# A change to a kernel

A Trainium2 kernel in raw Bass. Each change is traced through the code before it is run; then its result is given, and at the end why.

## The inputs

From the reference program:

~~~python
kernel_name = 'mk_gps_d1_gnn_r16_8e442d'
~~~

The reference program's inputs, by name, type and shape:

~~~text
x: float32 [3125, 256]
src: int32 [50000]
dst: int32 [50000]
edge_type_3: int32 [50000]
L0_gnn_conv_w: float32 [3, 3, 256, 256]
L0_gnn_gru_wih: float32 [3, 768, 256]
L0_gnn_gru_whh: float32 [3, 768, 256]
L0_gnn_gru_bih: float32 [3, 768]
L0_gnn_gru_bhh: float32 [3, 768]
L0_gnn_ln_gamma: float32 [256]
L0_gnn_ln_beta: float32 [256]
L0_mix_Wqkv: float32 [768, 256]
L0_mix_bqkv: float32 [768]
L0_mix_Wproj: float32 [256, 256]
L0_mix_bproj: float32 [256]
L0_mix_temperature: float32 [1, 8, 1, 1]
L0_ffn_Wg: float32 [256, 8]
L0_ffn_bg: float32 [8]
L0_ffn_W1: float32 [8, 256, 1024]
L0_ffn_b1: float32 [8, 1024]
L0_ffn_W2: float32 [8, 1024, 256]
L0_ffn_b2: float32 [8, 256]
~~~

## The kernel

This version passes the check below. Parts that the changes do not touch are left out, as marked.

~~~python
import concourse.bass as bass
from concourse import mybir
from contextlib import ExitStack
F32 = mybir.dt.float32
F16 = mybir.dt.float16
BF16 = mybir.dt.bfloat16
I16 = mybir.dt.int16
I32 = mybir.dt.int32
ALU = mybir.AluOpType
ACT = mybir.ActivationFunctionType
AX = mybir.AxisListType
N, C, E = 3125, 256, 50000
STEPS, TYPES = 3, 3
P = 128
KC = C // P
PT = 112
TILES = 28
NP = PT * TILES
GW = 4 * PT
GROUPS = NP // GW
LAST = N - PT * (TILES - 1)
# ... lines 22 to 39 left out
HEADS, HD = 8, 32
ND = HD // 2 + 1
FEAT = ND * HD + HD + 1
FCH = (FEAT + P - 1) // P
FP = FCH * P
VD = HD + 1
SC = float(HD) ** 0.25
# ... lines 47 to 50 left out
def counted(eng, sem, base):
    count = [0]
    def step(ins):
        count[0] += 1
        ins.then_inc(sem, 1)
        eng.wait_ge(sem, base + count[0])
        return count[0]
    return step
def scoped(nc, ctx):
    mine = []
    def sem(name):
        mine.append(nc.alloc_semaphore(name))
        return mine[-1]
# ... lines 64 to 68 left out
def gps_layer_kernel(nc, A):
    def sb(name, shape, dt=F32):
        return nc.alloc_sbuf_tensor(name, shape, dt)
    sem = nc.alloc_semaphore
# ... lines 73 to 77 left out
    sums = nc.dram_tensor("h_sums", [NP, C], F32).ap()
# ... lines 79 to 82 left out
    ident = sb("ident", [P, P])
    ones = sb("ones", [1, 512])
# ... lines 85 to 94 left out
    with nc.Block() as block:
        @block.gpsimd
        def _(e):
            e.memset(ident[:, :], 0.0).then_inc(s_z, 1)
            e.wait_ge(s_z, 1)
            e.affine_select(out=ident[:, :], in_=ident[:, :], compare_op=ALU.not_equal, fill=1.0,
                            base=0, pattern=[[-1, P]], channel_multiplier=1).then_inc(s_c, 1)
            e.memset(ones[:, :], 1.0).then_inc(s_c, 1)
            e.iota(iota_d[:, :], [[1, DT]], base=0, channel_multiplier=0).then_inc(s_c, 1)
        @block.vector
        def _(e):
            e.wait_ge(s_c, 3)
            for t in range(TYPES):
                e.tensor_scalar(iota_keys[:, t * DT:(t + 1) * DT], iota_d[:, :], TYPEKEY * t, None, ALU.add).then_inc(cdve, 1)
            e.wait_ge(cdve, 3)
    edge_tables(nc, A, ones, keys, bases, idx0, idx1, tab)
    with nc.sbuf_tensor("acc_mix", [PT, TILES, C], F32) as acc:
        with nc.sbuf_tensor("xnT", [P, KC, NP], F32) as xnT:
# ... lines 113 to 116 left out
    with nc.sbuf_tensor("acc", [PT, TILES, C], F32) as acc:
        gnn_out(nc, A, acc, acc_rows, sums)
        ffn(nc, A, acc, ident, ones, slots_in, slots_out, out)
def edge_tables(nc, A, ones, keys, bases, idx0, idx1, tab):
    with ExitStack() as ctx:
        sem = scoped(nc, ctx)
        def sb(name, shape, dt=F32):
            return ctx.enter_context(nc.sbuf_tensor(name, shape, dt))
        def ps(name, shape):
            return ctx.enter_context(nc.psum_tensor(name, shape, F32))
# ... lines 127 to 133 left out
        low, high, span = (sb(f"e_{n}", [1, NB]) for n in ("low", "high", "span"))
# ... lines 135 to 143 left out
        with nc.Block() as block:
# ... lines 145 to 155 left out
            def _(e):
                e.memset(anti[:, :], 0.0).then_inc(e_io, 1)
                e.wait_ge(e_io, 1)
                e.affine_select(out=anti[:, :], in_=anti[:, :], compare_op=ALU.not_equal, fill=1.0,
                                base=1 - P, pattern=[[1, P]], channel_multiplier=1).then_inc(e_io, 1)
# ... lines 161 to 223 left out
def normalise(nc, tag, acc, xnT, ident, load=None, rows=None, cols=None, keep=None):
    with ExitStack() as ctx:
        sem = scoped(nc, ctx)
# ... lines 227 to 231 left out
        xr = ctx.enter_context(nc.sbuf_tensor(f"{tag}_xr", [PT, 2, C], F32))
        pt = [ctx.enter_context(nc.psum_tensor(f"{tag}_pt{i}", [P, KC, 256], F32)) for i in range(2)]
        n_z, n_in, n_d, n_v, n_s, n_x, n_t, n_c, n_o, n_g, n_l, n_b = (sem(f"norm_{tag}_{n}") for n in (
            "zeroed", "loaded", "dve", "var", "std", "rows", "turned", "copied", "stored", "high", "low", "stats"))
        with nc.Block() as block:
            @block.vector
            def _(e):
# ... lines 239 to 241 left out
                with e.Fori(0, TILES) as i:
                    e.bn_stats(stats[:, bass.ds(i, 1), :].rearrange("p a c -> p (a c)"), acc[:, bass.ds(i, 1), :].rearrange("p a c -> p (a c)")).then_inc(n_b, 1)
# ... lines 244 to 249 left out
                e.sem_inc(n_v, 1)
                e.wait_ge(n_s, 1)
                step(e.reciprocal(rstd[:, :], std[:, :]))
                with e.Fori(0, TILES // 2) as pair:
                    i = pair * 2
                    for b in range(2):
# ... lines 256 to 258 left out
                        e.tensor_scalar(xr[:, b, :], acc[:, bass.ds(i + b, 1), :].rearrange("p a c -> p (a c)"),
                                        mv[:, bass.ds(i + b, 1), 0], rstd[:, bass.ds(i + b, 1)],
                                        ALU.subtract, ALU.mult).then_inc(n_x, 1)
                        if rows is not None:
                            e.wait_ge(n_g, i + b + 1)
                            e.tensor_tensor(gm[:, bass.ds(i + b, 1), C:2 * C].rearrange("p a c -> p (a c)"), xr[:, b, :],
                                            gm[:, bass.ds(i + b, 1), 0:C].rearrange("p a c -> p (a c)"), ALU.subtract).then_inc(n_l, 1)
            @block.scalar
            def _(e):
                e.wait_ge(n_v, 1)
                e.activation(std[:, :], rstd[:, :], ACT.Sqrt).then_inc(n_s, 1)
                if keep is not None:
                    e.sem_inc(n_g, 2)
                with e.Fori(0, TILES // 2) as pair:
                    i = pair * 2
                    for b in range(2):
                        e.wait_ge(n_x, i + b + 1)
                        if rows is not None:
                            e.activation(gm[:, bass.ds(i + b, 1), 0:C].rearrange("p a c -> p (a c)"), xr[:, b, :], ACT.Copy).then_inc(n_g, 1)
                        if keep is not None:
                            e.activation(keep[:, bass.ds(i + b, 1), :].rearrange("p a c -> p (a c)"), xr[:, b, :], ACT.Copy).then_inc(n_g, 1)
                        e.wait_ge(n_t, i + b + 3)
                        e.activation(xnT[:, :, bass.ds((i + b) * PT, PT)], pt[b][:, :, 0:PT], ACT.Copy).then_inc(n_c, 1)
            @block.tensor
            def _(e):
                e.sem_inc(n_c, 2)
                e.sem_inc(n_t, 2)
                with e.Fori(0, TILES // 2) as pair:
                    i = pair * 2
                    for b in range(2):
                        e.wait_ge(n_x, i + b + 1)
                        e.wait_ge(n_c, i + b + 1)
                        for k in range(KC):
                            last = e.transpose(pt[b][:, k, 0:PT], xr[:, b, k * P:(k + 1) * P], ident[0:PT, 0:PT])
                        last.then_inc(n_t, 1)
            @block.sync
            def _(e):
                if load is not None:
                    n = PT * (TILES - 1)
                    e.dma_start(acc[:, 0:TILES - 1, :], load[0:n, :].rearrange("(i p) c -> p i c", p=PT)).then_inc(n_in, 16)
                    e.wait_ge(n_z, 1)
                    e.dma_start(acc[0:LAST, TILES - 1, :], load[n:N, :]).then_inc(n_in, 16)
                    e.wait_ge(n_l, TILES)
                    e.dma_start(rows.rearrange("(i p) c -> p i c", p=PT), gm[:, :, :]).then_inc(n_o, 16)
                    e.wait_ge(n_c, TILES + 2)
                    e.dma_start(cols, xnT[:, :, :]).then_inc(n_o, 16)
                    e.wait_ge(n_o, 32)
def mix(nc, A, acc, xnT, ident, ones):
    with ExitStack() as ctx:
        m_parts = ctx.enter_context(nc.sbuf_tensor("moments", [P, HEADS * FCH, 3, VD], BF16))
        qT = [ctx.enter_context(nc.sbuf_tensor(f"q_cols{i}", [P, KC, NP], F16)) for i in range(2)]
        mix_moments(nc, A, xnT, ident, ones, m_parts, qT)
        yo = ctx.enter_context(nc.sbuf_tensor("mix_y", [PT, TILES, C], F32))
        mix_queries(nc, ident, m_parts, qT, yo)
        mix_project(nc, A, acc, ident, ones, yo)
def mix_moments(nc, A, xnT, ident, ones, m_parts, qT):
    with ExitStack() as ctx:
        sem = scoped(nc, ctx)
        def sb(name, shape, dt=F32):
# ... lines 318 to 509 stand in the diff
                step(e.tensor_tensor(M[:, :, :], M[:, :, :], m_parts[:, :, 0, :], ALU.subtract))
                step(e.tensor_copy(m_parts[:, :, 1, :], M[:, :, :]))
                step(e.tensor_tensor(m_parts[:, :, 2, :], M[:, :, :], m_parts[:, :, 1, :], ALU.subtract))
def mix_queries(nc, ident, m_parts, qT, yo):
    with ExitStack() as ctx:
        sem = scoped(nc, ctx)
        def sb(name, shape, dt=F32):
            return ctx.enter_context(nc.sbuf_tensor(f"mq_{name}", shape, dt))
        def ps(name, shape):
            return ctx.enter_context(nc.psum_tensor(f"mq_{name}", shape, F32))
        HPC = P // HD
        wrap = sb("wrap", [P, HPC, HD + HD // 2])
        sel = sb("sel", [P, HPC, FP], F16)
        rep = sb("rep", [P, HPC, P], F16)
        ones_row = sb("ones_row", [1, GW], F16)
        one_rows = sb("one_rows", [1, P], F16)
        a = [sb(f"a{b}", [P, GW]) for b in range(2)]
        F = [sb(f"F{c}", [P, GW]) for c in range(FCH)]
        zero = sb("zero", [1, P], F16)
        zero_y = sb("zero_y", [1, 4 * 3 * VD], F16)
        Fh = [[sb(f"Fh{b}{c}", [P, GW], F16) for c in range(FCH)] for b in range(2)]
        Fl = [[sb(f"Fl{b}{c}", [P, GW], F16) for c in range(FCH)] for b in range(2)]
        yr = sb("yr", [PT, 4, 1])
        ysum = sb("ysum", [PT, 4, VD])
        pa = ps("pa", [P, GW])
        pb = [ps(f"pb{c}", [P, GW]) for c in range(FCH)]
        py = [ps(f"py{b}", [PT, 4, 3, VD]) for b in range(2)]
        S = {n: sem(f"mq_{n}") for n in ("set", "ready", "a", "a_out", "b", "feat", "f_hi", "f_lo", "f_lo_pool", "y", "recip", "y_out")}
        TURNS = GROUPS * HEADS
        ON_POOL = (0, 1, 3)
        ON_DVE = [c for c in range(FCH) if c not in ON_POOL]
        def rows(c):
            return 2 * HD if c == FCH - 1 else P
        def turns(body, lead):
            def run(e):
                if lead:
                    lead(e, 0, 0)
                with e.Fori(0, TURNS // 2 - 1) as p:
                    for b in range(2):
                        body(e, p * 2 + b, b, True)
                body(e, TURNS - 2, 0, True)
                body(e, TURNS - 1, 1, False)
            return run
        with nc.Block() as block:
            @block.vector
            def _(e):
                step = counted(e, S["set"], 0)
                for hh in range(HPC):
                    step(e.tensor_copy(wrap[:, hh, 0:HD], ident[:, hh * HD:(hh + 1) * HD]))
                    step(e.tensor_copy(wrap[:, hh, HD:HD + HD // 2], ident[:, hh * HD:hh * HD + HD // 2]))
                step(e.memset(sel[:, :, :], 0.0))
                w4 = wrap[:, :, :].ap
                win = bass.AP(wrap[:, :, :].tensor, wrap[:, :, :].offset, [list(w4[0]), [HD + HD // 2, HPC], [1, ND], [1, HD]])
# ... lines 563 to 574 left out
                e.sem_inc(S["ready"], 1)
                e.sem_inc(S["f_lo"], len(ON_DVE))
                e.sem_inc(S["feat"], FCH + 1)
                e.sem_inc(S["y_out"], 2)
                def low(e, w, b, c):
                    e.wait_ge(S["f_hi"], w * FCH + c + 1 + FCH)
                    e.wait_ge(S["y"], w + 1)
                    e.tensor_tensor(Fl[b][c][0:rows(c), :], F[c][0:rows(c), :], Fh[b][c][0:rows(c), :], ALU.subtract).then_inc(S["f_lo"], 1)
                def features(e, w, b):
                    e.wait_ge(S["a_out"], w + 2)
                    for c in range(FCH):
                        u = w * FCH + c
                        e.wait_ge(S["b"], u + 1)
                        e.wait_ge(S["f_hi"], u + 1)
                        if c in ON_POOL:
                            e.wait_ge(S["f_lo_pool"], w * len(ON_POOL) + ON_POOL.index(c) + 1)
                        else:
                            e.wait_ge(S["f_lo"], w * len(ON_DVE) + ON_DVE.index(c) + 1)
                        e.tensor_tensor(F[c][0:rows(c), :], a[b][0:rows(c), :], pb[c][0:rows(c), :], ALU.mult).then_inc(S["feat"], 1)
# ... lines 594 to 611 left out
            def _(e):
                e.sem_inc(S["a_out"], 1)
                e.sem_inc(S["f_hi"], FCH)
                def high(e, w, b):
# ... lines 616 to 622 left out
                def body(e, w, b, more):
                    if more:
                        high(e, w + 1, 1 - b)
                turns(body, high)(e)
            @block.gpsimd
            def _(e):
                e.sem_inc(S["f_lo_pool"], len(ON_POOL))
                def low(e, w, b):
                    for c in ON_POOL:
                        e.wait_ge(S["f_hi"], w * FCH + c + 1 + FCH)
                        e.wait_ge(S["y"], w + 1)
                        e.tensor_tensor(Fl[b][c][0:rows(c), :], F[c][0:rows(c), :], Fh[b][c][0:rows(c), :], ALU.subtract).then_inc(S["f_lo_pool"], 1)
                def body(e, w, b, more):
                    if more:
                        low(e, w + 1, 1 - b)
                turns(body, low)(e)
            @block.tensor
            def _(e):
# ... lines 641 to 645 left out
                def factor(e, w, bank, s, o, last_chunk):
                    g, h = w // HEADS, w % HEADS
                    for i in range(2):
                        mm = e.matmul(bank[:, :], s[:, bass.ds(h % HPC, 1), o:o + P].rearrange("p a c -> p (a c)"),
                                      qT[i][:, bass.ds(h // HPC, 1), bass.ds(g * GW, GW)].rearrange("p a c -> p (a c)"),
                                      start=(i == 0), stop=(i == 1 and not last_chunk))
                    if last_chunk:
                        mm = e.matmul(bank[:, :], one_rows[:, :], ones_row[:, :], start=False, stop=True)
# ... lines 654 to 657 left out
                def multiply(e, w, b, c):
# ... lines 659 to 667 left out
                    for t in range(4):
                        for f, parts in ((Fh, 3), (Fl, 2)):
                            mm = e.matmul(py[b][:, t, 0:parts, :].rearrange("p i e -> p (i e)"), f[b][c][:, t * PT:(t + 1) * PT],
# ... lines 671 to 677 left out
                def body(e, w, b, more):
                    if more:
                        vector(e, w + 1, 1 - b)
                    for c in range(FCH):
                        if more:
                            rotated(e, w + 1, 1 - b, c)
                        mm = multiply(e, w, b, c)
                    mm.then_inc(S["y"], 1)
                turns(body, lead)(e)
def mix_project(nc, A, acc, ident, ones, yo):
    with ExitStack() as ctx:
        sem = scoped(nc, ctx)
        def sb(name, shape, dt=F32):
            return ctx.enter_context(nc.sbuf_tensor(f"mp_{name}", shape, dt))
        def ps(name, shape):
            return ctx.enter_context(nc.psum_tensor(f"mp_{name}", shape, F32))
# ... lines 694 to 699 left out
        S = {n: sem(f"mp_{n}") for n in ("in", "ys", "turned", "yT", "sum", "added")}
        PAIRS = TILES // 2
        def tiles(body):
            def run(e):
                with e.Fori(0, PAIRS - 1) as p:
                    for b in range(2):
                        body(e, p * 2 + b, b, True)
                body(e, TILES - 2, 0, True)
                body(e, TILES - 1, 1, False)
            return run
        with nc.Block() as block:
            @block.sync
            def _(e):
                e.dma_start(wp[:, :, :], A["WprojT"].rearrange("(k p) n -> p k n", p=P)).then_inc(S["in"], 16)
                e.dma_start(bp[:, :], A["L0_mix_bproj"].rearrange("(a n) -> a n", a=1)).then_inc(S["in"], 16)
            @block.scalar
            def _(e):
# ... lines 717 to 719 left out
                def body(e, i, b, more):
                    if more:
                        turn(e, i + 1, 1 - b)
                    e.wait_ge(S["turned"], i + 3)
                    e.wait_ge(S["sum"], i + 1)
                    e.activation(yT[b][:, :, :], pt[b][:, :, :], ACT.Copy).then_inc(S["yT"], 1)
# ... lines 726 to 728 left out
            def _(e):
                e.sem_inc(S["turned"], 2)
                e.sem_inc(S["sum"], 2)
                e.wait_ge(S["in"], 32)
                def turn(e, i, b):
                    e.wait_ge(S["ys"], i + 1)
                    e.wait_ge(S["yT"], i + 1)
                    for k in range(KC):
                        mm = e.transpose(pt[b][:, k, :], ys[b][:, k * P:(k + 1) * P], ident[0:PT, 0:PT])
                    mm.then_inc(S["turned"], 1)
                def body(e, i, b, more):
# ... lines 740 to 749 left out
            def _(e):
                e.sem_inc(S["yT"], 2)
                e.sem_inc(S["added"], 2)
                def body(e, i, b, more):
                    e.wait_ge(S["sum"], i + 3)
                    r = acc[:, bass.ds(i, 1), :].rearrange("p a c -> p (a c)")
                    e.tensor_tensor(r, r, po[b][:, :], ALU.add).then_inc(S["added"], 1)
                tiles(body)(e)
def gnn_weights(nc, A, products, acc, acc_rows):
    with ExitStack() as ctx:
        sem = scoped(nc, ctx)
        wm = ctx.enter_context(nc.sbuf_tensor("gw_wm", [P, TYPES, STEPS, KC, C], F32))
        wi = ctx.enter_context(nc.sbuf_tensor("gw_wi", [P, TYPES, KC, 3 * C], F32))
# ... lines 763 to 810 left out
        def sb(name, shape, dt=F32):
            return ctx.enter_context(nc.sbuf_tensor(f"g_{name}", shape, dt))
# ... lines 813 to 821 left out
        B["at"] = sb("at", [1, NB], I32)
# ... lines 823 to 831 left out
        sem = scoped(nc, ctx)
        def sb(name, shape, dt=F32):
            return ctx.enter_context(nc.sbuf_tensor(f"g{s}_{name}", shape, dt))
        def ps(name, shape):
            return ctx.enter_context(nc.psum_tensor(f"g{s}_{name}", shape, F32))
        names = ("w_in", "b_in", "set", "onehot", "batch", "added", "tables", "paced", "cleared", "ended", "pr", "pz", "pi", "ph", "r", "z", "t1", "t2", "n", "d",
                 "dz", "hnew", "turn", "rows_hi", "rows_lo", "hsum", "row_store", "col_store", "base_in")
        S = {n: sem(f"g{s}_{n}") for n in names}
# ... lines 840 to 843 left out
        rT, zT, t1, nT, dT, shift, at = B["rT"], B["zT"], B["t1"], B["nT"], B["dT"], B["shift"], B["at"]
        base = sb("base", [P, KC, GW]) if last_step else None
# ... lines 846 to 1077 left out
                    e.tensor_tensor(brz[:, :, :], bi[:, :, :], bh[:, :, :], ALU.add).then_inc(S["set"], 1)
                else:
                    e.sem_inc(S["set"], 1)
# ... lines 1081 to 1109 left out
        sem = scoped(nc, ctx)
        def sb(name, shape, dt=F32):
            return ctx.enter_context(nc.sbuf_tensor(f"go_{name}", shape, dt))
        gm = sb("sums", [PT, TILES, C])
# ... lines 1114 to 1124 left out
            def _(e):
                e.dma_start(gm[:, :, :], sums.rearrange("(i p) c -> p i c", p=PT)).then_inc(o_gm, 16)
                e.dma_start(gam[:, :], A["L0_gnn_ln_gamma"].rearrange("(a c) -> a c", a=1).to_broadcast([PT, C])).then_inc(o_in, 16)
                e.dma_start(bet[:, :], A["L0_gnn_ln_beta"].rearrange("(a c) -> a c", a=1).to_broadcast([PT, C])).then_inc(o_in, 16)
                e.dma_start(acc[:, :, :], acc_rows.rearrange("(i p) c -> p i c", p=PT)).then_inc(o_acc, 16)
            @block.scalar
            def _(e):
                e.wait_ge(o_v, 1)
                e.activation(std[:, :], rstd[:, :], ACT.Sqrt).then_inc(o_s, 1)
# ... lines 1134 to 1174 left out
        sem = scoped(nc, ctx)
        def sb(name, shape, dt=F32):
            return ctx.enter_context(nc.sbuf_tensor(f"fg_{name}", shape, dt))
        wg, bg = sb("wg", [P, KC, XPT]), sb("bg", [1, XPT])
        none = sb("none", [P, C])
        xs = [sb(f"xs{b}", [P, KC, PT]) for b in range(2)]
# ... lines 1181 to 1201 left out
            def _(e):
                e.iota(io_i[:, :], [[1, XPT]], base=0, channel_multiplier=0).then_inc(f_io, 1)
# ... lines 1204 to 1249 left out
        sem = scoped(nc, ctx)
        def sb(name, shape, dt=F32):
            return ctx.enter_context(nc.sbuf_tensor(f"fr_{name}", shape, dt))
        io_i, io = sb("io_i", [PT, XPT], I32), sb("io", [PT, XPT])
        before = sb("before", [PT, PT])
        column = sb("column", [PT, 1])
# ... lines 1256 to 1258 left out
        run = sb("run", [1, TILES + 1, XPT])
        count_i, count = sb("count_i", [1, XPT], I32), sb("count", [1, XPT])
        start = sb("start", [1, XPT + 1])
        base = sb("base", [1, XPT])
        offset = sb("offset", [1, TILES, XPT])
# ... lines 1264 to 1313 left out
            def _(e):
                e.wait_ge(r_taken, 1)
                flat = taken[:, :, :].rearrange("p t x -> p (t x)")
                e.matmul(pc[:, :], column[:, :], flat, start=True, stop=True).then_inc(r_count, 1)
                e.matmul(pr[:, :], before[:, :], flat, start=True, stop=False)
                e.wait_ge(r_off, 1)
                e.matmul(pr[:, :], ones[0:1, 0:PT], offset[:, :, :].rearrange("p t x -> p (t x)"), start=False, stop=True).then_inc(r_rank, 1)
def ffn_turn(nc, ident, slots_in, slotsT):
    with ExitStack() as ctx:
        sem = scoped(nc, ctx)
# ... lines 1324 to 1328 left out
        turned, copied = sem("ft_turned"), sem("ft_copied")
# ... lines 1330 to 1332 left out
            def _(e):
                with e.Fori(0, LOADS // 2) as pair:
                    for b in range(2):
                        n = pair * 2 + b
                        e.wait_ge(turned, n * H + H)
                        e.dma_start(xr[b][:, :, :], slots_in[bass.ds(n * PART * P, PART * P), :].rearrange("(a p) c -> p a c", p=P)).then_inc(loaded[b], 16)
# ... lines 1339 to 1353 left out
            def _(e):
                with e.Fori(0, LOADS) as n:
                    for q in range(H):
                        e.wait_ge(turned, n * H + q + 1 + 2 * H)
                        e.activation(slotsT[:, :, bass.ds(n * (PART * P) + q * 2 * P, 2 * P)], pt[q % 2][:, :, :], ACT.Copy).then_inc(copied, 1)
def ffn_experts(nc, A, slotsT, first_tile, slots_out):
    with ExitStack() as ctx:
        sem = scoped(nc, ctx)
        def sb(name, shape, dt=F32):
            return ctx.enter_context(nc.sbuf_tensor(f"f_{name}", shape, dt))
# ... lines 1364 to 1373 left out
        x_b, x_p1, x_h, x_p2, x_y, x_done = (sem(f"ffn_{n}") for n in ("bias", "hidden_sum", "hidden", "expert_sum", "rows", "expert_done"))
        NFT = SLOTS // ST
        def tiles(e, x):
            t0 = e.value_load(first_tile[0:1, x:x + 1], min_val=0, max_val=NFT - 1)
            t1 = e.value_load(first_tile[0:1, x + 1:x + 2], min_val=1, max_val=NFT)
            return e.Fori(t0, t1)
# ... lines 1380 to 1444 left out
        sem = scoped(nc, ctx)
# ... lines 1446 to 1451 left out
            def _(e):
                for n in range(2 * TILES):
                    if n >= RING:
                        e.wait_ge(used, n - RING + 1)
                    e.indirect_dma_start(y[n % RING][:, :], None, slots_out, bass.IndirectOffsetOnAxis(ap=pos[:, n % 2, n // 2:n // 2 + 1], axis=0)).then_inc(landed[n % RING], 16)
# ... lines 1457 to 1492 left out
    arrays, A = {}, {}
# ... lines 1494 to 1496 left out
        A[name] = nc.dram_tensor(f"in_{name}", a.shape, _mybir.dt.from_np(a.dtype), kind="ExternalInput").ap()
# ... lines 1498 to 1501 left out
~~~

## The check

Each version is built for the chip and then run in the instruction-level simulator with its race detector on. The run must end, and the outputs must be finite and agree with the reference within bounds. A version can fail by a data race, a semaphore race, a deadlock, NaN or inf, wrong values, a read of memory that it has not written, or a refusal by the build. The simulator fills memory that was never written with NaN and refuses most reads of bytes that still belong to an earlier tile. The race detector takes semaphore waits and drains, with what follows from them, as order. Queue order serves between TensorE's matmuls and transposes, except in the row-tile case below; on another engine it does not order a compute instruction's write after an earlier compute instruction's read, whatever the distance. It also counts as data races, when nothing orders them, two engines on one PSUM bank and 32-partition quadrant, reads included; two matmuls from different row tiles of one tiling mode into one bank and quadrant; and two Pool instructions in which different Q7 cores both read or both write the same 16 partitions, the cores being counted from each operand's start partition. A wait on an engine's compute instruction covers its earlier compute instructions. Most reads of SBUF or PSUM bytes last written under another tensor's name are refused, padding included.

## Change 1, to the kernel above

~~~diff
--- before.py
+++ after.py
@@ -318,192 +318,277 @@
             return ctx.enter_context(nc.sbuf_tensor(f"mk_{name}", shape, dt))
         def ps(name, shape):
             return ctx.enter_context(nc.psum_tensor(f"mk_{name}", shape, F32))
+        NF = ND * HD + HD
+        NW = NF + 1
+        HH = HEADS // 2
         w = sb("w", [P, KC, 3 * C])
-        wb = sb("wb", [1, 3 * C])
+        bq = sb("bq", [P, KC])
+        bq2 = sb("bq2", [KC, P])
+        bkv = sb("bkv", [3, 2 * C])
+        part = [sb(f"part{i}", [3, 2 * C], BF16) for i in range(3)]
+        left = sb("left", [3, 2 * C])
+        three = sb("three", [3, 2 * C])
+        bias3 = sb("bias3", [3, 2 * C], BF16)
+        ones3 = sb("ones3", [3, PT], BF16)
+        block_sum = sb("block_sum", [P, P // HD])
+        block_ones = sb("block_ones", [P, P // HD, HD])
         temp = sb("temp", [P, HEADS])
         tsq = sb("tsq", [P, HEADS])
         factor = sb("factor", [P, HEADS, FCH])
         M = sb("M", [P, HEADS * FCH, VD])
-        mask = sb("mask", [PT, TILES])
-        xs = [sb(f"xs{b}", [P, KC, PT]) for b in range(2)]
-        sq = sb("sq", [PT, 2 * C])
-        ss = sb("ss", [PT, 3, 2 * HEADS])
-        one = sb("one", [PT, HEADS])
-        ext = sb("ext", [PT, HEADS, HD + HD // 2])
-        qn = sb("qn", [PT, C])
-        F = sb("F", [PT, HEADS, ND * HD + HD])
-        Fh, Fl = ([sb(f"F{n}{b}", [PT, HEADS, FP], F16) for b in range(2)] for n in "hl")
-        vf, vr = sb("vf", [PT, HEADS, VD]), sb("vr", [PT, HEADS, VD])
-        v = [[sb(f"v{b}{i}", [PT, HEADS, VD], BF16) for i in range(3)] for b in range(2)]
-        zero = sb("zero", [P, 15 * VD])
-        pqk = [ps(f"pqk{b}", [PT, 2 * C]) for b in range(2)]
-        pv = [ps(f"pv{b}", [PT, C]) for b in range(2)]
-        pm = [ps(f"pm{i}", [P, 15 * VD]) for i in range(3)]
-        pqt = ps("pqt", [P, KC, PT])
-        S = {n: sem(f"mk_{n}") for n in ("in", "set", "vset", "dve", "pool", "xs", "proj", "pfree", "sq", "ss", "sqrt", "qn", "qt",
-                                         "q_hi", "q_lo", "feat", "f_hi", "f_lo", "f_lo_pool", "vf", "v_parts", "mm", "out")}
-        NF = ND * HD + HD
-        H2 = HEADS // 2
-        PAIRS = TILES // 2
-        def tiles(body):
-            def run(e):
-                with e.Fori(0, PAIRS - 1) as p:
-                    for b in range(2):
-                        body(e, p * 2 + b, b, True)
-                body(e, TILES - 2, 0, True)
-                body(e, TILES - 1, 1, False)
-            return run
-        def ext_window():
-            a = ext[:, :, :].ap
-            return bass.AP(ext[:, :, :].tensor, ext[:, :, :].offset, [list(a[0]), [HD + HD // 2, HEADS], [1, ND], [1, HD]])
+        mask = sb("mask", [PT, 1])
+        one = sb("one", [PT, HEADS, 1])
+        qc = [sb(f"qc{b}", [P, GW]) for b in range(2)]
+        qs = [sb(f"qs{b}", [P, GW]) for b in range(2)]
+        qr = [sb(f"qr{b}", [P, GW]) for b in range(2)]
+        qn = [sb(f"qn{b}", [P, GW]) for b in range(2)]
+        sq = [sb(f"sq{b}", [PT, C]) for b in range(2)]
+        ss = [sb(f"ss{b}", [PT, 3, HEADS]) for b in range(2)]
+        ext = [sb(f"ext{b}", [PT, HEADS, HD + HD // 2]) for b in range(2)]
+        F = [sb(f"F{b}", [PT, HEADS, NW]) for b in range(2)]
+        vf = [sb(f"vf{b}", [PT, HEADS, VD]) for b in range(2)]
+        sums = sb("sums", [P, 5 * 512])
+        pm = [ps(f"pm{i}", [P, 512]) for i in range(5)]
+        pkv = [ps(f"pkv{b}", [PT, 2 * C]) for b in range(2)]
+        S = {n: sem(f"mk_{n}") for n in ("in", "zero", "mask", "set", "biased", "bq_sum", "bq", "q_sum", "q_out", "q_norm", "q_root", "q_dve", "q_new", "q_hi", "q_lo",
+                                         "kv", "sq", "v", "ss", "root", "small", "ext", "wrap", "linear", "feat", "mm", "sums", "turned", "out")}
+        QT = GROUPS * KC
+        def column(h, f):
+            return (h // 2) * NW + f
+        def pieces(h):
+            a, b = column(h, 0), column(h, NW)
+            cut = (a // 512 + 1) * 512
+            return ((a, cut), (cut, b))
         with nc.Block() as block:
             @block.sync
             def _(e):
                 e.dma_start(w[:, :, :], A["WqkvT"].rearrange("(k p) n -> p k n", p=P)).then_inc(S["in"], 16)
-                e.dma_start(wb[:, :], A["L0_mix_bqkv"].rearrange("(a n) -> a n", a=1)).then_inc(S["in"], 16)
+                e.dma_start(bq2[:, :], A["L0_mix_bqkv"][0:C].rearrange("(k p) -> k p", p=P)).then_inc(S["in"], 16)
+                e.dma_start(bkv[:, :], A["L0_mix_bqkv"][C:3 * C].rearrange("(a n) -> a n", a=1).to_broadcast([3, 2 * C])).then_inc(S["in"], 16)
                 e.dma_start(temp[:, :], A["L0_mix_temperature"].rearrange("a h b c -> (a b c) h").to_broadcast([P, HEADS])).then_inc(S["in"], 16)
             @block.gpsimd
             def _(e):
-                e.memset(mask[:, :], 1.0 / N).then_inc(S["set"], 1)
+                e.memset(mask[:, :], 1.0 / N).then_inc(S["zero"], 1)
+                e.wait_ge(S["zero"], 1)
+                e.affine_select(out=mask[:, :], in_=mask[:, :], compare_op=ALU.is_ge, fill=0.0, base=LAST - 1,
+                                pattern=[[0, 1]], channel_multiplier=-1).then_inc(S["mask"], 1)
+            @block.tensor
+            def _(e):
+                def project(i):
+                    if i >= 2:
+                        e.wait_ge(S["sq"], i - 1)
+                        e.wait_ge(S["v"], i - 1)
+                        e.wait_ge(S["ext"], i - 1)
+                    for k in range(KC):
+                        e.matmul(pkv[i % 2][:, :], xnT[:, k, i * PT:(i + 1) * PT], w[:, k, C:3 * C], start=(k == 0), stop=False)
+                    e.matmul(pkv[i % 2][:, :], ones3[:, :], bias3[:, :], start=False, stop=True).then_inc(S["kv"], 1)
+                def query(n):
+                    g, m = n // KC, n % KC
+                    if n >= 2:
+                        e.wait_ge(S["q_out"], 2 * (n - 1))
+                    for k in range(KC):
+                        mm = e.matmul(pm[n % 2][:, 0:GW], w[:, k, m * P:(m + 1) * P], xnT[:, k, g * GW:(g + 1) * GW], start=(k == 0), stop=(k == KC - 1))
+                    mm.then_inc(S["q_sum"], 1)
+                def norm(n):
+                    e.wait_ge(S["q_out"], 2 * (n + 1))
+                    if n >= 2:
+                        e.wait_ge(S["q_root"], n - 1)
+                    e.matmul(pm[2 + n % 2][:, 0:GW], block_ones[:, :, :].rearrange("p a b -> p (a b)"), qs[n % 2][:, :], start=True, stop=True).then_inc(S["q_norm"], 1)
+                e.wait_ge(S["in"], 16 * 4)
+                e.matmul(pm[4][:, 0:KC], bq2[:, :], ident[0:KC, 0:KC], start=True, stop=True).then_inc(S["bq_sum"], 1)
                 e.wait_ge(S["set"], 1)
-                m = mask[:, TILES - 1:TILES]
-                e.affine_select(out=m, in_=m, compare_op=ALU.is_ge, fill=0.0, base=LAST - 1,
-                                pattern=[[0, 1]], channel_multiplier=-1).then_inc(S["set"], 1)
-                e.sem_inc(S["v_parts"], 1)
-                e.wait_ge(S["vset"], 1)
-                none = zero[0:PT, 0:HEADS * VD].rearrange("p (h e) -> p h e", h=HEADS)
-                e.sem_inc(S["f_lo_pool"], 1)
-                def body(e, i, b, more):
-                    n = 3 * i
-                    e.wait_ge(S["vf"], i + 1)
-                    e.wait_ge(S["mm"], i + 1)
-                    e.tensor_tensor(v[b][0][:, :, :], vf[:, :, :], none, ALU.subtract).then_inc(S["pool"], 1)
-                    e.wait_ge(S["pool"], n + 1)
-                    e.tensor_tensor(vr[:, :, :], vf[:, :, :], v[b][0][:, :, :], ALU.subtract).then_inc(S["pool"], 1)
-                    e.wait_ge(S["pool"], n + 2)
-                    e.tensor_tensor(v[b][1][:, :, :], vr[:, :, :], none, ALU.subtract).then_inc(S["pool"], 1)
-                    e.wait_ge(S["pool"], n + 3)
-                    e.tensor_tensor(v[b][2][:, :, :], vr[:, :, :], v[b][1][:, :, :], ALU.subtract).then_inc(S["v_parts"], 1)
-                    e.wait_ge(S["f_hi"], 2 * i + 2)
-                    e.tensor_tensor(Fl[b][:, H2:HEADS, 0:NF], F[:, H2:HEADS, :], Fh[b][:, H2:HEADS, 0:NF], ALU.subtract).then_inc(S["f_lo_pool"], 1)
-                tiles(body)(e)
+                for n in range(QT):
+                    query(n)
+                    if n:
+                        norm(n - 1)
+                norm(QT - 1)
+                e.wait_ge(S["biased"], 1)
+                project(0)
+                project(1)
+                e.wait_ge(S["q_root"], QT)
+                for i in range(TILES):
+                    e.wait_ge(S["v"], i + 1)
+                    e.wait_ge(S["linear"], i + 1)
+                    e.wait_ge(S["feat"], i + 1)
+                    for h in range(0, HEADS, 2):
+                        for half in range(2):
+                            for d in range(2):
+                                a, b = pieces(h + d)[half]
+                                f = a - column(h + d, 0)
+                                mm = e.matmul(pm[a // 512][64 * d:64 * d + VD, a % 512:a % 512 + b - a], vf[i % 2][:, h + d, :], F[i % 2][:, h + d, f:f + b - a],
+                                              start=(i == 0 and a % 512 == 0), stop=(i == TILES - 1), skip_group_check=True)
+                    mm.then_inc(S["mm"], 1)
+                    if i + 2 < TILES:
+                        project(i + 2)
+                e.wait_ge(S["sums"], 10)
+                for m in range(3):
+                    for j in range(min(15, HEADS * FCH - 15 * m)):
+                        h, c = (15 * m + j) // FCH, (15 * m + j) % FCH
+                        r = 64 * (h % 2)
+                        o = column(h, c * P)
+                        mm = e.matmul(pm[m][:, j * VD:(j + 1) * VD], sums[:, o:o + P], ident[:, r:r + VD], start=(j == 0), stop=True, skip_group_check=True)
+                    mm.then_inc(S["turned"], 1)
             @block.scalar
             def _(e):
-                def load_x(e, i, b):
-                    e.wait_ge(S["proj"], i + 1)
-                    e.activation(xs[b][:, :, :], xnT[:, :, bass.ds(i * PT, PT)], ACT.Copy).then_inc(S["xs"], 1)
-                def body(e, i, b, more):
-                    e.wait_ge(S["proj"], i + 3)
-                    e.activation(sq[:, :], pqk[b][:, :], ACT.Square).then_inc(S["sq"], 1)
+                def query(n):
+                    m = n % KC
+                    e.wait_ge(S["q_sum"], n + 1)
+                    if n >= 2:
+                        e.wait_ge(S["q_norm"], n - 1)
+                        e.wait_ge(S["q_new"], n - 1)
+                    e.activation(qs[n % 2][:, :], pm[n % 2][:, 0:GW], ACT.Square, bias=bq[:, m:m + 1]).then_inc(S["q_out"], 1)
+                    e.activation(qc[n % 2][:, :], pm[n % 2][:, 0:GW], ACT.Identity, bias=bq[:, m:m + 1]).then_inc(S["q_out"], 1)
+                def root(n):
+                    e.wait_ge(S["q_norm"], n + 1)
+                    if n >= 2:
+                        e.wait_ge(S["q_new"], n - 1)
+                    e.activation(qr[n % 2][:, :], pm[2 + n % 2][:, 0:GW], ACT.Sqrt, scale=1.0 / (16 * SC * SC)).then_inc(S["q_root"], 1)
+                def high(n):
+                    g, m = n // KC, n % KC
+                    e.wait_ge(S["q_new"], n + 1)
+                    e.activation(qT[0][:, m, g * GW:(g + 1) * GW], qn[n % 2][:, :], ACT.Copy).then_inc(S["q_hi"], 1)
+                def spread(i):
+                    e.wait_ge(S["kv"], i + 1)
+                    if i >= 2:
+                        e.wait_ge(S["ss"], i - 1)
+                        e.wait_ge(S["mm"], i - 1)
+                    e.activation(sq[i % 2][:, :], pkv[i % 2][:, 0:C], ACT.Square).then_inc(S["sq"], 1)
+                    v = pkv[i % 2][:, C:2 * C].rearrange("p (h d) -> p h d", h=HEADS)
+                    if i < TILES - 1:
+                        e.activation(vf[i % 2][:, :, 1:VD], v, ACT.Copy, scale=1.0 / N).then_inc(S["v"], 1)
+                    else:
+                        e.wait_ge(S["mask"], 1)
+                        e.activation(vf[i % 2][:, :, 1:VD], v, ACT.Identity, scale=mask[:, 0:1])
+                        e.activation(vf[i % 2][:, :, 0:1], one[:, :, :], ACT.Identity, scale=mask[:, 0:1]).then_inc(S["v"], 1)
+                def scale(i):
                     e.wait_ge(S["ss"], i + 1)
-                    e.activation(ss[:, 1, :], ss[:, 0, :], ACT.Sqrt).then_inc(S["sqrt"], 1)
-                    if more:
-                        load_x(e, i + 1, 1 - b)
-                    e.wait_ge(S["mm"], i + 1)
-                    for half in range(2):
-                        e.wait_ge(S["feat"], 2 * i + half + 1)
-                        hs = slice(half * H2, (half + 1) * H2)
-                        e.activation(Fh[b][:, hs, 0:NF], F[:, hs, :], ACT.Copy).then_inc(S["f_hi"], 1)
-                    e.wait_ge(S["qt"], i + 2)
-                    e.activation(qT[0][:, :, bass.ds(i * PT, PT)], pqt[:, :, :], ACT.Copy).then_inc(S["q_hi"], 1)
-                load_x(e, 0, 0)
-                tiles(body)(e)
-            @block.tensor
-            def _(e):
-                e.sem_inc(S["proj"], 2)
-                e.sem_inc(S["qt"], 1)
-                e.sem_inc(S["mm"], 2)
-                e.wait_ge(S["in"], 16 * 3)
-                e.wait_ge(S["vset"], 1)
-                for m in range(3):
-                    e.matmul(pm[m][:, :], zero[:, 0:P], zero[:, :], start=True, stop=False, skip_group_check=True)
-                def project(e, i, b):
-                    e.wait_ge(S["xs"], i + 1)
-                    e.wait_ge(S["pfree"], i + 1)
-                    for o, bank, n in ((0, pqk[b], 2 * C), (2 * C, pv[b], C)):
-                        for k in range(KC):
-                            e.matmul(bank[:, :], xs[b][:, k, :], w[:, k, o:o + n], start=(k == 0), stop=False)
-                        mm = e.matmul(bank[:, :], ones[0:1, 0:PT], wb[:, o:o + n], start=False, stop=True)
-                    mm.then_inc(S["proj"], 1)
-                def body(e, i, b, more):
-                    e.wait_ge(S["qn"], i + 1)
-                    e.wait_ge(S["q_lo"], i + 1)
-                    for k in range(KC):
-                        mm = e.transpose(pqt[:, k, :], qn[:, k * P:(k + 1) * P], ident[0:PT, 0:PT])
-                    mm.then_inc(S["qt"], 1)
-                    if more:
-                        project(e, i + 1, 1 - b)
-                    e.wait_ge(S["f_lo"], i + 1)
-                    e.wait_ge(S["f_lo_pool"], i + 2)
-                    e.wait_ge(S["v_parts"], i + 2)
-                    for u in range(HEADS * FCH):
-                        h, c, j = u // FCH, u % FCH, u % 15
-                        for f, parts in ((Fh[b], v[b]), (Fl[b], v[b][0:2])):
-                            for part in parts:
-                                mm = e.matmul(pm[u // 15][:, j * VD:(j + 1) * VD], f[:, h, c * P:(c + 1) * P], part[:, h, :],
-                                              start=False, stop=False, skip_group_check=True)
-                    mm.then_inc(S["mm"], 1)
-                project(e, 0, 0)
-                tiles(body)(e)
+                    e.activation(ss[i % 2][:, 1, :], ss[i % 2][:, 0, :], ACT.Sqrt, scale=1.0 / (16 * SC * SC)).then_inc(S["root"], 1)
+                def copies(i):
+                    e.wait_ge(S["ext"], i + 1)
+                    e.activation(ext[i % 2][:, :, HD:HD + HD // 2], ext[i % 2][:, :, 0:HD // 2], ACT.Copy).then_inc(S["wrap"], 1)
+                    e.activation(F[i % 2][:, :, ND * HD:NF], ext[i % 2][:, :, 0:HD], ACT.Copy).then_inc(S["linear"], 1)
+                e.wait_ge(S["bq"], 1)
+                for n in range(QT + 2):
+                    if n < QT:
+                        query(n)
+                    if 0 < n <= QT:
+                        root(n - 1)
+                    if n > 1:
+                        high(n - 2)
+                spread(0)
+                scale(0)
+                for i in range(TILES):
+                    if i + 1 < TILES:
+                        spread(i + 1)
+                    copies(i)
+                    if i + 1 < TILES:
+                        scale(i + 1)
+                for m in range(5):
+                    e.wait_ge(S["mm"], TILES)
+                    e.activation(sums[0:VD, m * 512:min((m + 1) * 512, HH * NW)], pm[m][0:VD, 0:min(512, HH * NW - m * 512)], ACT.Copy).then_inc(S["sums"], 1)
             @block.vector
             def _(e):
-                step = counted(e, S["vset"], 0)
-                step(e.memset(zero[:, :], 0.0))
-                step(e.memset(one[:, :], 1.0))
-                for f in Fh + Fl:
-                    step(e.memset(f[:, :, NF:FP], 0.0))
-                for f in Fh:
-                    step(e.memset(f[:, :, NF:NF + 1], 1.0))
-                e.wait_ge(S["in"], 16 * 3)
+                step = counted(e, S["small"], 0)
+                for hh in range(P // HD):
+                    step(e.tensor_reduce(block_sum[:, hh:hh + 1], ident[:, hh * HD:(hh + 1) * HD], AX.X, ALU.add))
+                step(e.tensor_copy(block_ones[:, :, :], block_sum[:, :].unsqueeze(2).to_broadcast([P, P // HD, HD])))
+                e.sem_inc(S["set"], 1)
+                e.wait_ge(S["bq_sum"], 1)
+                e.tensor_copy(bq[:, :], pm[4][:, 0:KC]).then_inc(S["bq"], 1)
+                e.memset(sums[:, :], 0.0)
+                e.memset(one[:, :, :], 1.0)
+                e.memset(ones3[:, :], 1.0)
+                for b in range(2):
+                    e.memset(vf[b][:, :, 0:1], 1.0 / N)
+                    e.memset(F[b][:, :, NF:NW], 1.0)
+                e.wait_ge(S["in"], 16 * 4)
+                step(e.tensor_copy(part[0][:, :], bkv[:, :]))
+                step(e.tensor_tensor(left[:, :], bkv[:, :], part[0][:, :], ALU.subtract))
+                step(e.tensor_copy(part[1][:, :], left[:, :]))
+                step(e.tensor_tensor(left[:, :], left[:, :], part[1][:, :], ALU.subtract))
+                step(e.tensor_copy(part[2][:, :], left[:, :]))
+                step(e.tensor_scalar(three[:, :], part[0][:, :], ident[0:3, 0:1], None, ALU.mult))
+                step(e.scalar_tensor_tensor(out=three[:, :], in0=part[1][:, :], scalar=ident[0:3, 1:2], in1=three[:, :], op0=ALU.mult, op1=ALU.add))
+                step(e.scalar_tensor_tensor(out=bias3[:, :], in0=part[2][:, :], scalar=ident[0:3, 2:3], in1=three[:, :], op0=ALU.mult, op1=ALU.add))
+                e.sem_inc(S["biased"], 1)
                 step(e.tensor_tensor(tsq[:, :], temp[:, :], temp[:, :], ALU.mult))
                 step(e.tensor_scalar(factor[:, :, :], tsq[:, :].unsqueeze(2).to_broadcast([P, HEADS, FCH]), 1.0 / 16, None, ALU.mult))
                 for c in (0, FCH - 1):
                     step(e.tensor_scalar(factor[0:HD, :, c], factor[0:HD, :, c], 0.5, None, ALU.mult))
                 step(e.tensor_scalar(factor[HD:2 * HD, :, FCH - 1], temp[HD:2 * HD, :], SC ** 2, None, ALU.mult))
-                step(e.memset(factor[2 * HD:3 * HD, :, FCH - 1], 16 * SC ** 4))
-                e.wait_ge(S["set"], 2)
-                e.sem_inc(S["pfree"], 2)
-                e.sem_inc(S["q_lo"], 1)
-                KS = 7
-                def body(e, i, b, more):
-                    step = counted(e, S["dve"], KS * i)
+                step(e.memset(factor[2 * HD:P, :, FCH - 1], 0.0))
+                step(e.memset(factor[2 * HD:2 * HD + 1, :, FCH - 1], 16 * SC ** 4))
+                def query(n):
+                    g, m = n // KC, n % KC
+                    q = counted(e, S["q_dve"], 2 * n)
+                    e.wait_ge(S["q_root"], n + 1)
+                    q(e.tensor_scalar(qr[n % 2][:, :], qr[n % 2][:, :], 1e-12 / (4 * SC * SC), None, ALU.max))
+                    q(e.reciprocal(qr[n % 2][:, :], qr[n % 2][:, :]))
+                    if n >= 2:
+                        e.wait_ge(S["q_hi"], n - 1)
+                        e.wait_ge(S["q_lo"], n - 1)
+                    e.wait_ge(S["q_out"], 2 * (n + 1))
+                    e.tensor_tensor(qn[n % 2][:, :], qc[n % 2][:, :], qr[n % 2][:, :], ALU.mult).then_inc(S["q_new"], 1)
+                def low(n):
+                    g, m = n // KC, n % KC
+                    e.wait_ge(S["q_hi"], n + 1)
+                    e.tensor_tensor(qT[1][:, m, g * GW:(g + 1) * GW], qn[n % 2][:, :], qT[0][:, m, g * GW:(g + 1) * GW], ALU.subtract).then_inc(S["q_lo"], 1)
+                def squares(i):
                     e.wait_ge(S["sq"], i + 1)
-                    e.tensor_reduce(ss[:, 0, :], sq[:, :].rearrange("p (h d) -> p h d", h=2 * HEADS), AX.X, ALU.add).then_inc(S["ss"], 1)
-                    e.wait_ge(S["v_parts"], i + 1)
-                    e.tensor_scalar(vf[:, :, 1:VD], pv[b][:, :].rearrange("p (h d) -> p h d", h=HEADS), mask[:, bass.ds(i, 1)], None, ALU.mult)
-                    e.tensor_scalar(vf[:, :, 0:1], one[:, :].unsqueeze(2), mask[:, bass.ds(i, 1)], None, ALU.mult).then_inc(S["vf"], 1)
-                    e.wait_ge(S["sqrt"], i + 1)
-                    step(e.tensor_scalar(ss[:, 2, 0:HEADS], ss[:, 1, 0:HEADS], SC, 1e-12, ALU.mult, ALU.max))
-                    step(e.tensor_scalar(ss[:, 2, HEADS:2 * HEADS], ss[:, 1, HEADS:2 * HEADS], 1e-12, None, ALU.max))
-                    step(e.reciprocal(ss[:, 2, :], ss[:, 2, :]))
-                    step(e.tensor_scalar(ss[:, 2, 0:HEADS], ss[:, 2, 0:HEADS], 4 * SC * SC, None, ALU.mult))
-                    step(e.tensor_scalar(ss[:, 2, HEADS:2 * HEADS], ss[:, 2, HEADS:2 * HEADS], 4 * SC, None, ALU.mult))
-                    e.wait_ge(S["qt"], i + 1)
-                    e.tensor_tensor(qn[:, :].rearrange("p (h d) -> p h d", h=HEADS), pqk[b][:, 0:C].rearrange("p (h d) -> p h d", h=HEADS),
-                                    ss[:, 2, 0:HEADS].unsqueeze(2).to_broadcast([PT, HEADS, HD]), ALU.mult).then_inc(S["qn"], 1)
-                    step(e.tensor_tensor(ext[:, :, 0:HD], pqk[b][:, C:2 * C].rearrange("p (h d) -> p h d", h=HEADS),
-                                         ss[:, 2, HEADS:2 * HEADS].unsqueeze(2).to_broadcast([PT, HEADS, HD]), ALU.mult))
-                    e.sem_inc(S["pfree"], 1)
-                    step(e.tensor_copy(ext[:, :, HD:HD + HD // 2], ext[:, :, 0:HD // 2]))
-                    win = ext_window()
-                    for half in range(2):
-                        if half:
-                            e.wait_ge(S["f_lo_pool"], i + 1)
-                        hs = slice(half * H2, (half + 1) * H2)
-                        e.tensor_copy(F[:, hs, ND * HD:NF], ext[:, hs, 0:HD])
-                        for h in range(half * H2, (half + 1) * H2):
-                            ins = e.tensor_tensor(F[:, h, 0:ND * HD].rearrange("p (d j) -> p d j", d=ND),
-                                                  ext[:, h, 0:HD].unsqueeze(1).to_broadcast([PT, ND, HD]), win[:, h, :, :], ALU.mult)
+                    if i >= 2:
+                        e.wait_ge(S["ext"], i - 1)
+                    e.tensor_reduce(ss[i % 2][:, 0, :], sq[i % 2][:, :].rearrange("p (h d) -> p h d", h=HEADS), AX.X, ALU.add).then_inc(S["ss"], 1)
+                def inverse(i):
+                    r = counted(e, S["out"], 2 * i)
+                    e.wait_ge(S["root"], i + 1)
+                    r(e.tensor_scalar(ss[i % 2][:, 2, :], ss[i % 2][:, 1, :], 1e-12 / (4 * SC), None, ALU.max))
+                    r(e.reciprocal(ss[i % 2][:, 2, :], ss[i % 2][:, 2, :]))
+                def extend(i):
+                    if i >= 2:
+                        e.wait_ge(S["feat"], i - 1)
+                        e.wait_ge(S["linear"], i - 1)
+                    e.wait_ge(S["kv"], i + 1)
+                    e.tensor_tensor(ext[i % 2][:, :, 0:HD], pkv[i % 2][:, 0:C].rearrange("p (h d) -> p h d", h=HEADS),
+                                    ss[i % 2][:, 2, :].unsqueeze(2).to_broadcast([PT, HEADS, HD]), ALU.mult).then_inc(S["ext"], 1)
+                def features(i, h):
+                    x = ext[i % 2]
+                    a = x[:, :, :].ap
+                    W = HD + HD // 2
+                    turned = bass.AP(x[:, :, :].tensor, x[:, h:h + 1, :].offset, [list(a[0]), [W, 2], [1, ND], [1, HD]])
+                    if h == 0:
+                        e.wait_ge(S["wrap"], i + 1)
+                        if i >= 2:
+                            e.wait_ge(S["mm"], i - 1)
+                    ins = e.tensor_tensor(F[i % 2][:, h:h + 2, 0:ND * HD].rearrange("p h (d j) -> p h d j", d=ND),
+                                          x[:, h:h + 2, 0:HD].unsqueeze(2).to_broadcast([PT, 2, ND, HD]), turned, ALU.mult)
+                    if h == HEADS - 2:
                         ins.then_inc(S["feat"], 1)
-                    e.wait_ge(S["f_hi"], 2 * i + 1)
-                    e.tensor_tensor(Fl[b][:, 0:H2, 0:NF], F[:, 0:H2, :], Fh[b][:, 0:H2, 0:NF], ALU.subtract).then_inc(S["f_lo"], 1)
-                    e.wait_ge(S["q_hi"], i + 1)
-                    e.tensor_tensor(qT[1][:, :, bass.ds(i * PT, PT)], pqt[:, :, :], qT[0][:, :, bass.ds(i * PT, PT)], ALU.subtract).then_inc(S["q_lo"], 1)
-                tiles(body)(e)
-                e.wait_ge(S["mm"], TILES + 2)
-                step = counted(e, S["out"], 0)
+                for n in range(QT + 1):
+                    if n < QT:
+                        query(n)
+                    if n:
+                        low(n - 1)
+                squares(0)
+                inverse(0)
+                extend(0)
+                for i in range(TILES):
+                    if i + 1 < TILES:
+                        squares(i + 1)
+                    features(i, 0)
+                    features(i, 2)
+                    if i + 1 < TILES:
+                        inverse(i + 1)
+                    features(i, 4)
+                    if i + 1 < TILES:
+                        extend(i + 1)
+                    features(i, 6)
+                for m in range(5):
+                    e.wait_ge(S["mm"], TILES)
+                    e.tensor_copy(sums[64:64 + VD, m * 512:min((m + 1) * 512, HH * NW)], pm[m][64:64 + VD, 0:min(512, HH * NW - m * 512)]).then_inc(S["sums"], 1)
+                step = counted(e, S["out"], 2 * TILES)
                 for m in range(3):
                     n = min(15, HEADS * FCH - 15 * m)
+                    e.wait_ge(S["turned"], m + 1)
                     step(e.tensor_copy(M[:, 15 * m:15 * m + n, :], pm[m][:, 0:n * VD].rearrange("p (u e) -> p u e", e=VD)))
                 step(e.tensor_tensor(M[:, :, :], M[:, :, :], factor[:, :, :].rearrange("p h c -> p (h c)").unsqueeze(2).to_broadcast([P, HEADS * FCH, VD]), ALU.mult))
                 step(e.tensor_copy(m_parts[:, :, 0, :], M[:, :, :]))
~~~

### Trace

1. The single hunk rewrites `mix_moments`.
- Allocations: new `bq`, `bq2`, `bkv`, `part`, `left`, `three`, `bias3`, `ones3`, `block_sum`, `block_ones`, two-slot `qc/qs/qr/qn/sq/ss/ext/F/vf`, `sums` [128, 2560]; PSUM `pm[0..4]`, `pkv[0..1]`; helpers `column`, `pieces`.
- Sync: four DMAs on `in`.
- GpSimd: only `mask` [112, 1].
- Tensor: `query`, `norm`, `project`, moment matmuls, final turns into `pm[0..2]`.
- Scalar: `query`, `root`, `high`, `spread`, `scale`, `copies`, `sums[0:33]`.
- Vector: setup, bias split, `factor`, `query`, `low`, key pipeline, `sums[64:97]`, `M`.

2. Constants: ND 17, NF 576, NW 577, FCH 5, VD 33, GW 448, QT 14, LAST 101, HH*NW 2308. PSUM: five plus two tensors of 2 KiB per partition, 7 of 8 banks. The SBUF total cannot be formed, since allocations are left out; the four float16 `Fh/Fl` of 10 KiB each go. `in` reaches 64, matching both waits `16 * 4`.

3. `pieces`: h=0 gives (0,512),(512,577); h=2 (577,1024),(1024,1154); h=4 (1154,1536),(1536,1731); h=6 (1731,2048),(2048,2308). Each piece stays in one bank; widest 512. `start` holds at i=0 for a = 0, 512, 1024, 1536, 2048: the first write into each bank, once for d=0 (partitions 0-32) and once for d=1 (64-96). The Trainium skill, "PSUM — Partial Sum Buffer", states that the first flag clears the bits of the whole bank on the quadrants written, and a later matmul overwrites where the bit is clear. So h=2's (577,1024), at bank 1 columns 65-511, overwrites leftovers of the query phase at i=0 and accumulates afterwards. The two d groups lie in quadrants 0-1 and 2-3, on disjoint bits.

4. Reuse of `pm` from queries. Tensor waits `q_root >= 14` before the moments. Scalar's root(13) comes after query(13), and a wait covers earlier instructions, so reads of `pm[0..3]` are complete. `pm[4]` was read by vector's `bq` copy; scalar waits `bq >= 1` first, so `q_root` follows it.

5. Query loop. Tensor query(2) waits `q_out >= 2` (scalar query(0), two increments), freeing `pm[0]`. norm(n) waits `q_out >= 2(n+1)` and `q_root >= n-1`. Scalar query(2) waits `q_norm >= 1` (reader of `qs[0]`) and `q_new >= 1` (reader of `qc[0]`); vector query(0) needs `q_root >= 1` from root(0), issued in scalar trip 1. No cycle. root(n) waits `q_new >= n-1` before rewriting `qr`. Vector query(n) waits `q_hi` and `q_lo >= n-1` before rewriting `qn`; low(n-2) precedes it in the vector stream and high(n-2) needs only `q_new >= n-1`. Last trip: high(13), low(13) need `q_new` 14, `q_hi` 14, both reached.

6. Two engines on `pkv[b]`: scalar reads it in `spread` (Square, then the v copy), vector in `extend`. Does anything order the v copy of tile 0 before extend(0)? extend(0) follows inverse(0), which waits `root >= 1`. Scalar order is spread(0), scale(0); the Sqrt of scale(0) comes after the v copy, so the wait covers it. Middle: spread(i+1), copies(i), scale(i+1), then vector inverse(i+1), extend(i+1). Same chain. In reverse, spread(i+2) waits `kv >= i+3`, and project(i+2) waits `sq`, `v`, `ext >= i+1`. Bank access is serial.

7. Key-loop slots. `sq[b]`: spread(i) waits `ss >= i-1`. `vf[b]`: `mm >= i-1`. `ss[.,0]`: squares(i) waits `ext >= i-1`, which follows root(i-2). `ss[.,1]`: scale(i) waits `ss >= i+1`; squares(i) comes after inverse(i-2), whose steps are waited. `ss[.,2]`: inverse(i) against extend(i-2), covered by that `ext` wait. `ext[b][0:HD]`: extend(i) waits `feat`, `linear >= i-1`. The wrap write by copies(i) waits `ext >= i+1`, behind the `feat` wait. `F` linear part: copies(i) comes after spread(i), which waited `mm >= i-1`. `features` h=0 waits `wrap` and `mm`; the window for head h+1 reaches 48+16+31 = 95, inside two heads of 48.

8. Deadlock? Scalar trip i: spread(i+1) needs `mm >= i`, which needs `linear >= i` (copies(i-1), previous trip) and `feat >= i`. Vector trip i-1 needs `root >= i+1` from scale(i), also the previous trip. project(i+1) is issued after the matmuls of tile i-1. Progress holds. `out`: 2 per tile, 56 after tile 27, matching base `2 * TILES`. `sums` reaches 5 + 5 = 10.

9. Unwaited memsets on vector (`sums`, `one`, `ones3`, `vf[.,0:1]`, `F[.,576]`). The next `step` waits on a later vector instruction and covers them; `biased` carries that to tensor, `kv` to scalar. At i=27 scalar rewrites `vf[1][:, :, 0:1]` after `mm >= 26`. The first Identity has no increment; the second carries `v` and covers it.

10. Evacuation. Scalar reads `pm[m][0:33]` (quadrants 0, 1), vector `pm[m][64:97]` (quadrants 2, 3), both after `mm >= 28`: distinct quadrants, every column read was written. Tensor waits the full 10 before overwriting `pm[0..2]`. Turn reads: largest `o` = 1731+512 = 2243, end 2371 < 2560, memset to zero past 2308. All operands start at partition 0 with K=128. `turned >= m+1` orders vector's read of bank m while tensor writes bank m+1.

11. Values. For c=4 rows 0-63 are features 512-575, row 64 the ones column, rows 65-127 belong to the next head pair; `factor[64:128]` is zeroed, row 64 set, start partition 64. The foreign rows are finite, so they become 0. Scales: SC² = √32. New q factor 1/(‖q‖/(4·SC)) = 4·SC/‖q‖; old 4·SC²/(SC·‖q‖), equal. k: 4·SC/‖k‖ in both. `bq[p,k] = bq2[k,p]`, the bias of column k·128+p. `bias3` row r holds `part[r]`; `ones3` sums the three rows. `block_ones[p, q]` is 1 where p and q share a head. Padded rows: LAST-1-p >= 0 keeps 101 rows; the clamp keeps padded norms finite.

12. Legality. `pkv` accumulates float32 matmuls and then a bfloat16 pair; each instruction has matching dtypes and PSUM stays float32. The float32 moment matmul has a 33-column output at partition 64 and width up to 512; the Trainium skill, "TensorE: Matmul & The Clock Gate", allows a column tile starting at 64 and lets the output's start partition pick it. These are column tiles, both operands at partition 0. The bias `matmul` K=2, norm K=128 use different banks. The K=3 bias matmul starts at row 0, the same row position as the K=128 ones. Vector instructions take at most one PSUM input; two-input ones start at partition 0. The `features` patterns have three free dims each. `qT` is fully written: 2 chunks × 7 × 448 = 3136.

13. Forecast: no fault is established. The riskiest access is vector's `pkv` read beside scalar's v copy, closed by `e.wait_ge(S["root"], i + 1)`; next is the shared-bank accumulation, closed by `a % 512 == 0`. Residual risk lies in builder refusals and SBUF space. A pass is expected.

Verdict before the run: it passes the check (chance of passing: 66 in 100).

### Result

The version passed the check. It also gave the right result on a Trainium2 chip.

## Why change 1 passed

A near version failed with a data race:

~~~text
PsumBankConflict: PSUM bank conflict (core 0): PE WRITE(mk_pm0) and the earlier PE WRITE(mk_pm0) both use PSUM bank 0, partitions 0-31, and nothing orders them: the earlier instruction is PE instruction #657 and engine PE is only synchronized with PE instructions through #652. PSUM collision: two Tensor Engine matmuls from different row tiles (stationary operands at SBUF partitions 0 and 64, tiling mode 64x128) write the same PSUM bank quadrant (partitions 0-127 and 0-127) without ordering. The PE array runs different row tiles of one tiling mode concurrently; on trn2 this is NRT error 1004 (PSUM_COLLISION) at 4 or more fp32 columns per matmul and silently wrong sums at 1-2 columns.
[cut]
~~~

From that version to this one:

~~~diff
--- before.py
+++ after.py
@@ -427,5 +427,5 @@
                         r = 64 * (h % 2)
                         o = column(h, c * P)
-                        mm = e.matmul(pm[m][:, j * VD:(j + 1) * VD], sums[r:r + VD, o:o + P], ident[r:r + VD, r:r + VD], start=(j == 0), stop=True, skip_group_check=True)
+                        mm = e.matmul(pm[m][:, j * VD:(j + 1) * VD], sums[:, o:o + P], ident[:, r:r + VD], start=(j == 0), stop=True, skip_group_check=True)
                     mm.then_inc(S["turned"], 1)
             @block.scalar
~~~

The closest break is the final turn of `sums` into `pm[0..2]`. Even heads sit at partitions 0-32 of `sums`, odd heads at 64-96, and `pm[0]` and `pm[1]` take three heads each, `pm[2]` the last two: `pm[0]` gets h=0 (j=0-4), h=1 (j=5-9), h=2 (j=10-14), with no wait between them.

The near version used `sums[r:r + VD, o:o + P]` with `r = 64 * (h % 2)`, so the 33-row stationary operand alternated between partitions 0 and 64. That matches the message: row tiles at 0 and 64, mode 64x128, both writing `mk_pm0`. The pair #657 and its partner is likely an h=0 and an h=1 matmul.

The rule comes from the message and from the Trainium skill, "PSUM — Partial Sum Buffer", which agree: different row tiles of one tiling mode may not write one bank and quadrant without synchronisation.

This version passes `sums[:, o:o + P]` and `ident[:, r:r + VD]`. Every matmul contracts over all 128 rows from partition 0, so there is one tile and queue order serves; the identity columns pick rows r to r+32. The wider read also covers rows 33-63 and 97-127, which only `e.memset(sums[:, :], 0.0)` writes, so they are written and finite. The chip run gave the right result as well.

The trace in hindsight. Step 10 holds the deciding fact, "All operands start at partition 0 with K=128", but never ties it to the row-tile rule, and step 13 ranks other accesses as riskiest. Step 10 credits the memset only for columns past 2308, not for rows 33-63 and 97-127.

False: step 12, "2 chunks × 7 × 448 = 3136"; the product is 6272, with 3136 per chunk. Step 11, "rows 65-127 belong to the next head pair"; for heads 6 and 7 they are columns 2308-2370, memset zeros.

Step 2 left the SBUF total open because allocations are left out. The pass settles that and the doubt about refusals; the chip run supports the `a % 512 == 0` accumulation.

To carry over. When a change packs several matmul outputs into one PSUM bank, list the start partition and row count of each stationary operand: different row tiles of one tiling mode that write the same quadrant need a wait, an explicit drain or separate banks. If the operand is widened to 128 rows to avoid this, check who writes the extra rows.
